# A change to a kernel

A Trainium2 kernel in raw Bass. Each change is traced through the code before it is run; then its result is given, and at the end why.

## The inputs

From the reference program:

~~~python
kernel_name = 'mk_seq_postln_d1_jaxref_r4_32d902'
_drawn_inputs = setup_inputs
def setup_inputs(seed: int=0):
    np.random.seed(seed)
    _w = jnp.asarray
    def _L0_attn_setup():
        import jax, jax.numpy as jnp
        import numpy as np
        B, N, D_IN, D_OUT, HEADS = (4, 1024, 256, 256, 16)
        D_HEAD = D_OUT // HEADS
        key = jax.random.key(seed)
        ks = jax.random.split(key, 5)
        x = jax.random.normal(ks[0], (B, N, D_IN), dtype=jnp.float32)
        s_in = 1.0 / np.sqrt(D_IN)
        s_out = 1.0 / np.sqrt(D_OUT)
        Wq = jax.random.normal(ks[1], (D_IN, D_OUT), dtype=jnp.float32) * s_in
        Wk = jax.random.normal(ks[2], (D_IN, D_OUT), dtype=jnp.float32) * s_in
        Wv = jax.random.normal(ks[3], (D_IN, D_OUT), dtype=jnp.float32) * s_in
        Wo = jax.random.normal(ks[4], (D_OUT, D_OUT), dtype=jnp.float32) * s_out
        bo = jnp.zeros((D_OUT,), dtype=jnp.float32)
        return {'x': x, 'Wq': Wq, 'Wk': Wk, 'Wv': Wv, 'Wo': Wo, 'bo': bo}
    _L0_attn_in = _L0_attn_setup()
    def _L0_ffn_setup():
        import jax, jax.numpy as jnp
        import numpy as np
        TOP_K = 2
        CAP_FACTOR = 1.25
        def _gelu(x):
            return 0.5 * x * (1.0 + jnp.tanh(jnp.sqrt(2.0 / jnp.pi) * (x + 0.044715 * x ** 3)))
        key = jax.random.key(seed)
        ks = jax.random.split(key, 6)
        B, S, D, F, E = (4, 512, 256, 1024, 8)
        return {'hidden_states': jax.random.normal(ks[0], (B, S, D), dtype=jnp.float32), 'wr': jax.random.normal(ks[1], (E, D), dtype=jnp.float32) * 0.02, 'w1': jax.random.normal(ks[2], (E, D, F), dtype=jnp.float32) * 0.02, 'b1': jnp.zeros((E, F), dtype=jnp.float32), 'w2': jax.random.normal(ks[3], (E, F, D), dtype=jnp.float32) * 0.02, 'b2': jnp.zeros((E, D), dtype=jnp.float32)}
    _L0_ffn_in = _L0_ffn_setup()
    _d = {'L0_attn_x': _L0_attn_in['x'], 'L0_attn_Wq': _L0_attn_in['Wq'], 'L0_attn_Wk': _L0_attn_in['Wk'], 'L0_attn_Wv': _L0_attn_in['Wv'], 'L0_attn_Wo': _L0_attn_in['Wo'], 'L0_attn_bo': _L0_attn_in['bo'], 'L0_ffn_wr': _L0_ffn_in['wr'], 'L0_ffn_w1': _L0_ffn_in['w1'], 'L0_ffn_b1': _L0_ffn_in['b1'], 'L0_ffn_w2': _L0_ffn_in['w2'], 'L0_ffn_b2': _L0_ffn_in['b2']}
    _x0 = _d['L0_attn_x']
    _d['L0_attn_x'] = jax.random.normal(jax.random.fold_in(jax.random.key(seed), 1), (16, 1024, 256), dtype=_x0.dtype)
    del _x0
    return _d
def setup_inputs(seed=0):
    import zlib
    import numpy as np
    out = dict(_drawn_inputs(seed))
    spreads = {'L0_attn_bo': (0.0, 0.1), 'L0_ffn_b1': (0.0, 0.306), 'L0_ffn_b2': (0.0, 0.1)}
    factors = {'L0_attn_Wq': 8.0, 'L0_attn_Wk': 8.0, 'L0_attn_Wv': 8.0, 'L0_attn_Wo': 8.0}
    for name, (base, spread) in spreads.items():
        noise = np.random.default_rng([zlib.crc32(name.encode()), seed]).standard_normal(out[name].shape)
        drawn = base * np.exp(spread * noise) if base else spread * noise
        out[name] = jnp.asarray(drawn.astype(out[name].dtype))
    for name, factor in factors.items():
        out[name] = (out[name] * factor).astype(out[name].dtype)
    return out
~~~

## The kernel

This version passes the check below. Parts that the changes do not touch are left out, as marked.

~~~python
import numpy as np
import concourse.bass as bass
from concourse import mybir
from contextlib import ExitStack
def build(nc, x, x_t, wq, wk, wv_t, wo, wo_t, bo, bo_t, wr_t, w1, b1_t, w2, b2, out):
    F = mybir.dt.float32
    R = mybir.dt.float32r
    I = mybir.dt.int32
    ALU = mybir.AluOpType
    ACT = mybir.ActivationFunctionType
    X = mybir.AxisListType.X
    NB, N, D = x.shape
    E, _, FF = w1.shape
    P = 128
    T = NB * N
    TILES = N // P
    PAIRS = TILES // 2
    DK = D // P
    FT = FF // P
    CAP = max(8, int(T * 2 // E * 1.25))
    SLOTS = E * CAP
    TCOLS = SLOTS // P
    BLK = 256
    UNITS = 4
    BT = BLK // P
    BLOCKS = CAP // BLK
    HEADS = 16
    CTX_SCALE = 1.0 / float(np.sqrt(D // HEADS)) / D
    EPS = 1e-5
    DROPPED = float(2 ** 23)
# ... lines 31 to 33 left out
    x1_dram = nc.dram_tensor("x1_rows", (T + BLK, D), F, kind="Internal").ap()
    EW = 4
    table_dram = nc.dram_tensor("slot_table", (SLOTS, EW), I, kind="Internal").ap()
# ... lines 37 to 39 left out
    table_rows = table_dram.rearrange("(p c) w -> p (c w)", p=P)
    outer = ExitStack()
    with outer:
        def sem(name):
            return outer.enter_context(nc.semaphore(name))
        def sems(name, n):
            return [sem(f"{name}{i}") for i in range(n)]
        apart = sem("apart")
        def wait_apart(eng, which, value):
            eng.wait_ge(which, value)
            eng.sem_inc(apart, 1)
        def keep(name, shape, dt=F):
            return outer.enter_context(nc.sbuf_tensor(name, shape, dt))
        ident = keep("ident", [P, P])
# ... lines 54 to 62 left out
        def load_expert(sp, e):
            sp.dma_start(w_raw[:, 0:W1].rearrange("p (k f) -> p k f", k=DK),
                         w1[e, :, :].rearrange("(k p) f -> p k f", p=P)).then_inc(w_loaded, 16)
            sp.dma_start(w_raw[:, W1:2 * W1].rearrange("p (k d) -> p k d", k=FT),
                         w2[e, :, :].rearrange("(k p) d -> p k d", p=P)).then_inc(w_loaded, 16)
        with ExitStack() as phase:
            def sb(name, shape, dt=F):
                return phase.enter_context(nc.sbuf_tensor(name, shape, dt))
            def ps(name, shape):
                return phase.enter_context(nc.psum_tensor(name, shape, F))
            DX = D + E
# ... lines 74 to 173 left out
            def batches(eng, body, peeled=1):
                for pair in range(peeled):
                    for u in range(2):
                        body(pair, u, pair == 0 and u == 0, False)
                with eng.Fori(peeled, NB // 2 - 1) as pair:
                    for u in range(2):
                        body(pair, u, False, False)
                for u in range(2):
                    body(NB // 2 - 1, u, False, u == 1)
            block_a = phase.enter_context(nc.Block())
            @block_a.sync
            def _(sp):
                def load_xt(b, k):
                    sp.dma_start(xt_raw[:, k * N:(k + 1) * N], xt_rows[b][:, k, :]).then_inc(xt_loaded, 16)
                def load_x(b, u, j):
                    two = slice(2 * j, 2 * j + 2)
                    sp.dma_start(x_raw[u][:, two, 0:D], x_rows[b].rearrange("p (t d) -> p t d", d=D)[:, two, :]).then_inc(x_loaded[u], 16)
                def column_chunks(w):
                    return w.rearrange("(k p) d -> p k d", p=P)
# ... lines 193 to 212 left out
                sp.wait_ge(pads_made, 2)
                sp.dma_start(table_rows, pad_entries[:, :, :].rearrange("p c w -> p (c w)")).then_inc(pads_stored, 16)
                for t in range(BT):
                    sp.dma_start(x1_dram[T + t * P:T + (t + 1) * P, :], zero_rows[:, :]).then_inc(pads_stored, 16)
                load_expert(sp, 0)
                sp.dma_start(b1_sb[:, :], b1_t).then_inc(bias_loaded, 16)
# ... lines 219 to 221 left out
                def rows_half(b, half):
                    return b.rearrange("p (t d) -> p t d", d=D)[:, half * TILES // 2:(half + 1) * TILES // 2, :]
                def store_alone(b, half):
                    sp.wait_ge(alone_done, 2 * b + half + 1)
                    sp.dma_start(rows_half(out_store[b], half), alone[:, half * TILES // 2:(half + 1) * TILES // 2, :]).then_inc(alone_stored, 16)
                def store_x1(b, u, half):
                    sp.wait_ge(x1_done, 2 * b + half + 1)
                    sp.dma_start(rows_half(x1_store[b], half), x1_sb[u][:, half * TILES // 2:(half + 1) * TILES // 2, 0:D]).then_inc(x1_stored[u], 16)
                def body(pair, u, x_left=True, xt_left=True, second=False):
                    b = pair * 2 + u
                    if x_left:
# ... lines 233 to 266 left out
            def _(pool):
                count = [0]
                def made(ins):
                    count[0] += 1
                    ins.then_inc(const_step, 1)
                    pool.wait_ge(const_step, count[0])
# ... lines 273 to 286 left out
                made(nc.gpsimd.tensor_copy(slot_next[:, :], slot_base[:, :]))
                made(nc.gpsimd.tensor_scalar(slot_end[:, :], slot_base[:, :], float(CAP), None, ALU.add))
                nc.gpsimd.memset(minus_half[:, :], -0.5).then_inc(consts_made, 1)
                nc.gpsimd.memset(zero_rows[:, :], 0.0).then_inc(pads_made, 1)
# ... lines 291 to 294 left out
                def norm_chain(b):
                    if not (isinstance(b, int) and b == 0):
                        pool.wait_ge(x1_done, 2 * b)
                    wait_apart(pool, mean_done, b + 1)
                    nc.gpsimd.tensor_scalar(rstd[:, :], mean_var[:, :, 1], EPS, None, ALU.add).then_inc(norm_step, 1)
                    pool.wait_ge(norm_step, 3 * b + 1)
                    nc.gpsimd.tensor_tensor(rstd[:, :], rstd[:, :], minus_half[:, :], ALU.pow).then_inc(norm_step, 1)
                    pool.wait_ge(norm_step, 3 * b + 2)
                    nc.gpsimd.tensor_tensor(nshift[:, :], mean_var[:, :, 0], rstd[:, :], ALU.mult).then_inc(norm_step, 1)
                    wait_apart(pool, norm_step, 3 * b + 3)
                    nc.gpsimd.tensor_scalar(nshift[:, :], nshift[:, :], -1.0, None, ALU.mult).then_inc(norm_ready, 1)
                def norm_again(b, u):
                    if not (isinstance(b, int) and b < 2):
                        pool.wait_ge(alone_done, 2 * b - 2)
                    nc.gpsimd.tensor_tensor(again[u][:, :], mean_var[:, :, 1], rstd[:, :], ALU.mult).then_inc(again_step, 1)
                    pool.wait_ge(again_step, 3 * b + 1)
                    nc.gpsimd.tensor_tensor(again[u][:, :], again[u][:, :], rstd[:, :], ALU.mult).then_inc(again_step, 1)
                    wait_apart(pool, again_step, 3 * b + 2)
                    nc.gpsimd.tensor_scalar(again[u][:, :], again[u][:, :], EPS, None, ALU.add).then_inc(again_step, 1)
                    pool.wait_ge(again_step, 3 * b + 3)
                    nc.gpsimd.tensor_tensor(again[u][:, :], again[u][:, :], minus_half[:, :], ALU.pow).then_inc(again_done, 1)
                def scatter(b, u):
                    wait_apart(pool, slots_ready, b + 1)
                    for t in range(TILES):
                        for c in range(2):
                            pool.indirect_dma_start(
                                out=table_dram, out_offset=bass.IndirectOffsetOnAxis(ap=where[u][:, c, t:t + 1], axis=0),
                                in_=entry[u][:, c, t, :], in_offset=None,
                                bounds_check=SLOTS - 1, oob_is_err=False).then_inc(entries_written[u], 16)
                pool.wait_ge(pads_stored, 16 * (1 + BT))
                def body(pair, u, first, last):
                    b = pair * 2 + u
                    if not first:
                        norm_chain(b - 1)
                        norm_again(b - 1, 1 - u)
                        scatter(b - 1, 1 - u)
                batches(pool, body, peeled=2)
                norm_chain(NB - 1)
                norm_again(NB - 1, 1)
                scatter(NB - 1, 1)
                for u in range(2):
                    pool.wait_ge(entries_written[u], 16 * 2 * TILES * (NB // 2))
            @block_a.scalar
            def _(act):
                def split_xt_hi(b, u, first=False):
                    act.wait_ge(xt_loaded, 32 * (b + 1))
                    if not first:
                        act.wait_ge(k_ready, PAIRS * (b - 1))
                    nc.scalar.activation(xt_hi[u], xt_raw[:, :], ACT.Copy).then_inc(xt_hi_done, 1)
                def k_softmax(b, u, o):
                    act.wait_ge(k_max_done, DK * b + o + 1)
                    nc.scalar.activation(k_exp[:, o, :], k_ps[:, :], ACT.Exp, bias=nk_max[:, u, o:o + 1],
                                         accum_out=zk[:, u, o:o + 1]).then_inc(k_exp_done, 1)
                def q_softmax(b, u, j, x_free=None):
                    act.wait_ge(q_max_done, PAIRS * b + j + 1)
                    for t in (2 * j, 2 * j + 1):
                        nc.scalar.activation(q_exp[u][:, t, :], q_ps[:, t % 2, 0:D], ACT.Exp,
                                             bias=nq_max[:, u, t:t + 1], accum_out=zq[:, u, t:t + 1]).then_inc(q_exp_done, 1)
                    if x_free is not None:
                        act.wait_ge(r_done, x_free)
                    nc.scalar.activation(x_raw[u][:, 2 * j:2 * j + 2, D:DX], q_ps[:, :, D:DX], ACT.Copy).then_inc(lx_done, 1)
                def normalize(b, u, half):
                    if half == 0:
                        act.wait_ge(norm_ready, b + 1)
                    for t in range(half * TILES // 2, (half + 1) * TILES // 2):
                        ins = nc.scalar.activation(x1_sb[u][:, t, 0:D], x1_sb[u][:, t, 0:D], ACT.Identity,
                                                   bias=nshift[:, t:t + 1], scale=rstd[:, t:t + 1])
                    ins.then_inc(x1_done, 1)
                def renormalize(b, u):
                    act.wait_ge(again_done, b + 1)
                    if not (isinstance(b, int) and b == 0):
                        act.wait_ge(alone_stored, 32 * b)
                    for half in range(2):
                        for t in range(half * TILES // 2, (half + 1) * TILES // 2):
                            ins = nc.scalar.activation(alone[:, t, :], x1_sb[u][:, t, 0:D], ACT.Copy, scale=again[u][:, t:t + 1])
                        ins.then_inc(alone_done, 1)
                def gate_exp(b):
                    act.wait_ge(gap_ready, b + 1)
                    nc.scalar.activation(gap_exp[:, :], gap[:, :], ACT.Exp).then_inc(gap_exp_done, 1)
# ... lines 374 to 380 left out
                def split_weights_hi(half):
                    if half == 0:
                        act.wait_ge(w_loaded, 32)
                        act.wait_ge(k_ready, PAIRS * NB)
                    nc.scalar.activation(w_hi[0][:, half * W1:(half + 1) * W1], w_raw[:, half * W1:(half + 1) * W1],
                                         ACT.Copy).then_inc(w_hi_done, 1)
                def body(pair, u, first, last):
                    b = pair * 2 + u
                    more = not last
                    split_next = not (isinstance(pair, int) and pair == NB // 2 - 1)
                    def kt_out(j):
                        act.wait_ge(kt_ready, PAIRS * b + j + 1)
                        if j >= 2:
                            act.wait_ge(kt_used, PAIRS * b + j - 1)
                        elif not first:
                            act.wait_ge(kt_used, PAIRS * b)
                        nc.scalar.activation(kt[:, j % 2, :], t_ps[:, j % 2, :], ACT.Copy).then_inc(kt_done, 1)
                    def qt(j):
                        act.wait_ge(qt_ready, PAIRS * b + j + 1)
                        if j >= 2:
                            act.wait_ge(o_ready, TILES * b + 2 * j - 2)
                        elif not first:
                            act.wait_ge(o_ready, TILES * b - 2 + 2 * j)
                        nc.scalar.activation(qt_hi[:, j % 2, :], t_ps[:, j % 2, :], ACT.Copy).then_inc(qt_hi_done, 1)
# ... lines 405 to 454 left out
            def _(dve):
                V = nc.vector
# ... lines 457 to 468 left out
                def split_xt_lo(b, u):
                    dve.wait_ge(xt_hi_done, b + 1)
                    V.tensor_tensor(xt_lo[u], xt_raw[:, :], xt_hi[u].bitcast(F), ALU.subtract).then_inc(xt_lo_done, 1)
# ... lines 472 to 478 left out
                def k_maximum(b, u, o):
                    dve.wait_ge(k_ready, PAIRS * b + 2 * o + 2)
                    V.reduce_max(nk_max[:, u, o:o + 1], k_ps[:, :], X, negate=True).then_inc(k_max_done, 1)
                def q_maximum(b, u, j):
                    dve.wait_ge(q_ready, PAIRS * b + j + 1)
                    V.reduce_max(nq_max[:, u, 2 * j:2 * j + 2], q_ps[:, :, 0:D], X, negate=True).then_inc(q_max_done, 1)
                for j in range(PAIRS):
                    if j == 1:
# ... lines 487 to 501 left out
                ROUTE_STEPS = 25
                def router(b, u, state):
                    logit = x1_sb[u][:, :, D:DX]
                    def step(ins):
                        ins.then_inc(route_step, 1)
                        state["k"] += 1
                        dve.wait_ge(route_step, ROUTE_STEPS * b + state["k"])
# ... lines 509 to 523 left out
                    def scale_gap():
                        dve.wait_ge(norm_ready, b + 1)
                        V.tensor_tensor(gap[:, :], gap[:, :], rstd[:, :], ALU.mult).then_inc(gap_ready, 1)
                    def ranked():
                        dve.wait_ge(rank_ready, b + 1)
                        step(V.tensor_tensor(slot[:, :, :], rank_ps, over_tiles(slot_next[:, :]), ALU.add))
                        V.tensor_tensor(slot_next[:, :], slot_next[:, :], total_ps, ALU.add)
                    def place():
                        step(V.tensor_tensor(late[:, :, :], slot[:, :, :], over_tiles(slot_end[:, :]), ALU.is_ge))
                        step(V.scalar_tensor_tensor(slot[:, :, :], late[:, :, :], DROPPED, slot[:, :, :], ALU.mult, ALU.add))
# ... lines 534 to 554 left out
                    def gates():
                        gate = entry[u][:, :, :, 2].bitcast(F)
                        dve.wait_ge(gap_exp_done, b + 1)
                        step(V.tensor_scalar(gate_sum[:, :], gap_exp[:, :], 1.0, None, ALU.add))
                        step(V.reciprocal(gate[:, 0, :], gate_sum[:, :]))
                        V.tensor_tensor(gate[:, 1, :], gap_exp[:, :], gate[:, 0, :], ALU.mult).then_inc(slots_ready, 1)
                        assert state["k"] == ROUTE_STEPS, state["k"]
                    return choose, scale_gap, ranked, place, address, gates
                def split_weights_lo(half):
                    part = slice(half * W1, (half + 1) * W1)
                    dve.wait_ge(w_hi_done, half + 1)
                    V.tensor_tensor(w_lo[0][:, part], w_raw[:, part], w_hi[0][:, part].bitcast(F), ALU.subtract).then_inc(w_split, 1)
                def statistics(b, u):
                    for t in range(TILES):
                        V.bn_stats(stats[:, t, :], x1_sb[u][:, t, 0:D]).then_inc(stats_done, 1)
                    if not (isinstance(b, int) and b == 0):
                        dve.wait_ge(again_done, b)
                    wait_apart(dve, stats_done, TILES * (b + 1))
                    for t in range(TILES):
                        ins = V.bn_aggr(mean_var[:, t, :], stats[:, t, :])
                    ins.then_inc(mean_done, 1)
                def body(pair, u, first, last):
                    b = pair * 2 + u
                    prev = pair if u == 1 else pair - 1
# ... lines 579 to 596 left out
                    dve.wait_ge(z_done, 3 * b + 2)
                    V.tensor_scalar(rzk[:, :], rzk[:, :], CTX_SCALE, None, ALU.mult).then_inc(z_done, 1)
                    if not first:
                        scale_gap()
# ... lines 601 to 620 left out
                    def qt(j):
                        dve.wait_ge(qt_hi_done, PAIRS * b + j + 1)
                        V.tensor_tensor(qt_lo[:, j % 2, :], t_ps[:, j % 2, :], qt_hi[:, j % 2, :].bitcast(F),
                                        ALU.subtract).then_inc(qt_lo_done, 1)
                    def residual(j):
                        if j == 0:
                            dve.wait_ge(lx_done, PAIRS * (b + 1))
                            if not (isinstance(pair, int) and pair == 0):
                                dve.wait_ge(x1_stored[u], 32 * pair)
                                dve.wait_ge(alone_done, 2 * b - 2)
                        for t in (2 * j, 2 * j + 1):
                            dve.wait_ge(o_ready, TILES * b + t + 1)
                            V.scalar_tensor_tensor(x1_sb[u][:, t, :], y_at[t % 2], rzq[:, t:t + 1], x_raw[u][:, t, :],
                                                   ALU.mult, ALU.add).then_inc(r_done, 1)
# ... lines 635 to 663 left out
                def plan_next(ins):
                    nonlocal steps
                    ins.then_inc(plan_step, 1)
                    steps += 1
                    dve.wait_ge(plan_step, steps)
# ... lines 669 to 680 left out
            def _(pe):
                def product(dst, a, b, start, stop):
                    nc.tensor.matmul(dst, a[0], b[0], start=start, stop=False)
                    nc.tensor.matmul(dst, a[0], b[1], start=False, stop=False)
                    return nc.tensor.matmul(dst, a[1], b[0], start=False, stop=stop)
# ... lines 686 to 690 left out
                def k_logits(b, u, j, start_of_all=False):
                    o, h = j // 2, j % 2
                    if h == 0 and not (start_of_all and o == 0):
                        pe.wait_ge(k_exp_done, DK * b + o)
                    for i in range(3 * DK):
                        k, part = i // 3, i % 3
                        w = (wk_hi, wk_hi, wk_lo)[part]
                        v = (xt_hi, xt_lo, xt_hi)[part][u]
                        ins = nc.tensor.matmul(k_ps[:, h * 512:(h + 1) * 512], w[:, k, o * P:(o + 1) * P],
                                               v[:, k * N + h * 512:k * N + (h + 1) * 512], start=(i == 0), stop=(i == 3 * DK - 1))
                    ins.then_inc(k_ready, 1)
                def q_logits(b, u, j, start_of_all=False):
                    if j == 0:
                        pe.wait_ge(xt_lo_done, b + 1)
                    if not (start_of_all and j == 0):
                        pe.wait_ge(lx_done, PAIRS * b + j)
                    for i in range(2):
                        t = 2 * j + i
                        for k in range(DK):
                            c = k * N + t * P
                            ins = product(q_ps[:, i, 0:DX], (xt_hi[u][:, c:c + P], xt_lo[u][:, c:c + P]),
                                          (wq_hi[:, k, :], wq_lo[:, k, :]), k == 0, k == DK - 1)
                    ins.then_inc(q_ready, 1)
                def rank(b):
                    pe.wait_ge(mask_ready, b + 1)
                    nc.tensor.matmul(total_ps, ones_r[:, :], mask_sum[:, :], start=True, stop=True)
                    nc.tensor.matmul(rank_ps, tri_r[:, :], mask_sum[:, :].rearrange("p (a e) -> p a e", a=1).broadcast_to([P, TILES, E]),
                                     start=True, stop=False)
                    for t in range(TILES - 1):
                        ins = nc.tensor.matmul(rank_ps[:, t + 1:TILES, :], ident_r[:, :],
                                               mask[:, t:t + 1, :].broadcast_to([P, TILES - 1 - t, E]),
                                               start=False, stop=(t == TILES - 2))
                    ins.then_inc(rank_ready, 1)
                def body(pair, u, first, last):
                    b = pair * 2 + u
                    more = not last
# ... lines 727 to 780 left out
                    def maps():
                        pe.wait_ge(g_lo_done, b + 1)
                        for o in range(DK):
                            for i in range(DK):
                                ins = product(m_ps[o], (g_hi[:, i, o * P:(o + 1) * P], g_lo[:, i, o * P:(o + 1) * P]),
                                              (wvo_hi[:, i, :], wvo_lo[:, i, :]), i == 0, i == DK - 1)
                        ins.then_inc(m_ready, 1)
                    def q_next(j):
                        if more:
                            q_logits(b + 1, 1 - u, j)
                    def k_next(j):
                        if more:
                            k_logits(b + 1, 1 - u, j)
# ... lines 794 to 833 left out
                for i in range(DK):
                    for o in range(DK):
                        ins = nc.tensor.matmul(m_ps[i], wv_in[:, o, i * P:(i + 1) * P], wo_in[:, o, :],
                                               start=(o == 0), stop=(o == DK - 1))
                ins.then_inc(wvo_ready, 1)
# ... lines 839 to 841 left out
        with ExitStack() as phase:
            def sb(name, shape, dt=F):
                return phase.enter_context(nc.sbuf_tensor(name, shape, dt))
            def ps(name, shape):
                return phase.enter_context(nc.psum_tensor(name, shape, F))
            w_hi[1] = sb("w_hi1", [P, 2 * DK * FF], R)
            w_lo[1] = sb("w_lo1", [P, 2 * DK * FF], R)
            table_in = sb("table_in", [P, TCOLS, EW], I)
            table = sb("table", [P, BT + TCOLS + 2 * BT, EW], I)
            pick_idx, base_idx, put_idx = (sb(f"{n}_idx", [P, BT], I) for n in ("pick", "base", "put"))
            gate = sb("gate", [P, BT, 2])
            part = sb("part", [P, BT])
# ... lines 854 to 856 left out
            sb("spare", [P, 32])
            rows = sb("rows", [P, BT, D])
            xt_hi, xt_lo = sb("bt_hi", [P, DK, BLK], R), sb("bt_lo", [P, DK, BLK], R)
            h_hi = sb("h_hi", [P, UNITS, 2 * BLK], R)
            h_lo = sb("h_lo", [P, UNITS, 2 * BLK], R)
            b2_sb = sb("b2_sb", [P, E * D])
            y_raw = sb("y_raw", [P, BT, D])
            y = sb("y", [P, BT, D])
            x1_next = sb("x1_next", [P, BT, D])
            base = sb("base", [P, BT, D])
            h_ps = ps("h_ps", [P, UNITS, 2 * BLK])
            y_ps = ps("y_ps", [P, BT, D])
            t_ps = ps("tb_ps", [P, 2 * BLK])
            table_loaded, table_padded = sem("table_loaded"), sem("table_padded")
            idx_ready, gathered = sem("idx_ready"), sem("gathered")
            put_done, put_ready = sem("put_done"), sem("put_ready")
            next_done, base_done, base_loaded = sem("next_done"), sem("base_done"), sem("base_loaded")
            var_done, root_done = sem("var_done"), sem("root_done")
            sum_step, pick_ready, base_ready, gate_ready = sem("sum_step"), sem("pick_ready"), sem("base_ready"), sem("gate_ready")
            xt_ready, bt_hi_done, bt_lo_done = sem("xt_ready"), sem("bt_hi_done"), sem("bt_lo_done")
            h_ready, gelu_done, h_hi_done, h_lo_done, h_used = (
                sem("h_ready"), sem("gelu_done"), sem("h_hi_done"), sem("h_lo_done"), sem("h_used"))
            y_raw_done, y_done, b2_loaded = sem("y_raw_done"), sem("y_done"), sem("b2_loaded")
            STEPS = 6
            block_b = phase.enter_context(nc.Block())
            def blocks_of(eng, e):
                return (eng.value_load(plan[0:1, bass.ds(e, 1)], min_val=5, max_val=BLOCKS),
                        eng.value_load(plan[0:1, bass.ds(e + E, 1)], min_val=0, max_val=(E - 1) * BLOCKS))
            def all_blocks(eng):
                return eng.value_load(plan[0:1, 2 * E:2 * E + 1], min_val=5 * E, max_val=E * BLOCKS)
            def experts(eng, body, between=None, first_body=None):
                with eng.Fori(0, E // 2) as half:
                    for eu in range(2):
                        if between is not None:
                            between(half, eu)
                        blocks, before = blocks_of(eng, half * 2 + eu)
                        if first_body is not None:
                            first_body(before, half * 2 + eu, eu)
                        with eng.Fori(0 if first_body is None else 1, blocks) as block:
                            body(before + block, half * 2 + eu, eu)
            def column(n, w):
                return table[:, bass.ds(n * BT, BT), w]
            @block_b.sync
            def _(sp):
                sp.dma_start(table_in[:, :, :].rearrange("p c w -> p (c w)"), table_rows).then_inc(table_loaded, 16)
                sp.dma_start(b2_sb[:, :], b2.rearrange("(a e) d -> a (e d)", a=1).broadcast_to([P, E * D])).then_inc(b2_loaded, 16)
                with sp.Fori(0, E - 1) as e:
                    sp.wait_ge(w_split, 2 + 8 * 2 * e)
                    load_expert(sp, e + 1)
            @block_b.gpsimd
            def _(pool):
                G = nc.gpsimd
                G.memset(table[:, 0:BT, :], 0).then_inc(table_padded, 1)
                G.memset(table[:, BT + TCOLS:, :], 0).then_inc(table_padded, 1)
                G.memset(minus_half[:, :], -0.5).then_inc(table_padded, 1)
                pool.wait_ge(table_padded, 3)
                for w in range(2):
                    G.iota(table[:, 0:BT, w], pattern=[[P, BT]], base=T, channel_multiplier=1).then_inc(table_padded, 1)
                    G.iota(table[:, BT + TCOLS:, w].rearrange("p (a t) -> p a t", t=BT), pattern=[[0, 2], [P, BT]], base=T, channel_multiplier=1).then_inc(table_padded, 1)
                pool.wait_ge(table_padded, 7)
                pool.wait_ge(table_loaded, 16)
                EC = CAP // P
                G.tensor_copy(table[:, BT:BT + EC, :], table_in[:, 0:EC, :]).then_inc(table_padded, 1)
                pool.wait_ge(table_padded, 8)
                def gather(n):
                    pool.wait_ge(next_done, n)
                    wait_apart(pool, pick_ready, n + 1)
                    for t in range(BT):
                        pool.indirect_dma_start(
                            out=rows[:, t, :], out_offset=None, in_=x1_dram,
                            in_offset=bass.IndirectOffsetOnAxis(ap=pick_idx[:, t:t + 1], axis=0)).then_inc(gathered, 16)
                def root(n):
                    pool.wait_ge(var_done, n + 1)
                    G.tensor_tensor(rstd[:, :], rstd[:, :], minus_half[:, :], ALU.pow).then_inc(root_done, 1)
                def take_up_sums(n):
                    pool.wait_ge(base_done, n + 1)
                    wait_apart(pool, base_ready, n + 1)
                    for t in range(BT):
                        pool.indirect_dma_start(
                            out=base[:, t, :], out_offset=None, in_=out_dram,
                            in_offset=bass.IndirectOffsetOnAxis(ap=base_idx[:, t:t + 1], axis=0),
                            bounds_check=T - 1, oob_is_err=False).then_inc(base_loaded, 16)
                def put(n):
                    wait_apart(pool, y_done, n + 1)
                    for t in range(BT):
                        pool.indirect_dma_start(
                            out=out_dram, out_offset=bass.IndirectOffsetOnAxis(ap=put_idx[:, t:t + 1], axis=0),
                            in_=y[:, t, :], in_offset=None,
                            bounds_check=T - 1, oob_is_err=False).then_inc(put_done, 16)
                G.tensor_copy(put_idx[:, :], table[:, 0:BT, 0]).then_inc(table_padded, 1)
                G.tensor_copy(pick_idx[:, :], table[:, BT:2 * BT, 0]).then_inc(pick_ready, 1)
                pool.wait_ge(y_raw_done, 1)
                wait_apart(pool, table_padded, 9)
                pool.indirect_dma_start(
                    out=out_dram, out_offset=bass.IndirectOffsetOnAxis(ap=put_idx[:, 0:1], axis=0),
                    in_=y_raw[:, 0, :], in_offset=None,
                    bounds_check=T - 1, oob_is_err=False).then_inc(put_done, 16)
                wait_apart(pool, pick_ready, 1)
                for t in range(BT):
                    pool.indirect_dma_start(
                        out=rows[:, t, :], out_offset=None, in_=x1_dram,
                        in_offset=bass.IndirectOffsetOnAxis(ap=pick_idx[:, t:t + 1], axis=0)).then_inc(gathered, 16)
                for e in range(1, E):
                    before = pool.value_load(plan[0:1, E + e:E + e + 1], min_val=5 * e, max_val=e * BLOCKS)
                    G.tensor_copy(table[:, bass.ds(before * BT + BT, EC), :],
                                  table_in[:, e * EC:(e + 1) * EC, :]).then_inc(table_padded, 1)
                    pool.wait_ge(table_padded, 9 + e)
                def first_body(n, e, eu):
                    gather(n + 1)
                    root(n)
                    put(n)
                    pool.wait_ge(put_done, 16 * BT * (n + 1) + 16)
                    take_up_sums(n)
                def body(n, e, eu):
                    gather(n + 1)
                    root(n)
                    take_up_sums(n)
                    put(n)
# ... lines 975 to 978 left out
                pool.wait_ge(put_done, 16 * BT * (total + 1) + 16)
                pool.wait_ge(gathered, 16 * BT * (total + 1))
            @block_b.scalar
            def _(act):
                def split_hi(n):
                    act.wait_ge(xt_ready, n + 1)
                    nc.scalar.activation(xt_hi[:, :, :].rearrange("p k n -> p (k n)"), t_ps[:, :], ACT.Copy).then_inc(bt_hi_done, 1)
                def lay_base(n):
                    act.wait_ge(sum_step, STEPS * n + 1)
                    act.wait_ge(next_done, n + 1)
                    nc.scalar.activation(base[:, :, :], x1_next[:, :, :], ACT.Copy).then_inc(base_done, 1)
                def keep_rows(n):
                    if not (isinstance(n, int) and n == 0):
                        act.wait_ge(base_done, n)
                    act.wait_ge(gathered, 16 * BT * (n + 1))
                    nc.scalar.activation(x1_next[:, :, :], rows[:, :, :], ACT.Copy).then_inc(next_done, 1)
                split_hi(0)
                keep_rows(0)
                def body(n, e, eu, late_base=0):
                    for g in range(UNITS):
                        wait_apart(act, h_ready, n * UNITS + g + 1)
                        for i in range(2):
                            half = h_ps[:, g, i * BLK:(i + 1) * BLK]
                            nc.scalar.activation(half, half, ACT.Gelu_apprx_tanh,
                                                 bias=b1_sb[:, bass.ds(e * FT + 2 * g + i, 1)]).then_inc(gelu_done, 1)
                        act.wait_ge(gelu_done, n * FT + 2 * g + 2)
                        nc.scalar.activation(h_hi[:, g, :], h_ps[:, g, :], ACT.Copy).then_inc(h_hi_done, 1)
                        if g == late_base:
                            lay_base(n)
                    split_hi(n + 1)
                    keep_rows(n + 1)
                with act.Fori(0, E // 2) as half:
                    for eu in range(2):
                        e = half * 2 + eu
                        blocks, before = blocks_of(act, e)
                        body(before, e, eu)
                        body(before + 1, e, eu, 2)
                        with act.Fori(2, blocks) as block:
                            body(before + block, e, eu)
            @block_b.vector
            def _(dve):
                V = nc.vector
                V.memset(base[:, :, :], 0.0)
                V.memset(y_raw[:, :, :], 0.0).then_inc(y_raw_done, 1)
                def split_lo(n):
                    dve.wait_ge(bt_hi_done, n + 1)
                    V.tensor_tensor(xt_lo[:, :, :].rearrange("p k n -> p (k n)"), t_ps[:, :],
                                    xt_hi[:, :, :].rearrange("p k n -> p (k n)").bitcast(F), ALU.subtract).then_inc(bt_lo_done, 1)
                def pick(n):
                    V.tensor_copy(pick_idx[:, :], column(n + 1, 0)).then_inc(pick_ready, 1)
                def gates(n):
                    V.tensor_copy(gate[:, :, :], table[:, bass.ds(n * BT, BT), 2:4].bitcast(F)).then_inc(gate_ready, 1)
                    dve.wait_ge(gate_ready, n + 1)
                    V.tensor_scalar(part[:, :], gate[:, :, 1], -1.0, 1.0, ALU.mult, ALU.add).then_inc(put_ready, 1)
                def add_up(n):
                    dve.wait_ge(y_raw_done, n + 1)
                    dve.wait_ge(put_ready, n + 1)
                    if not (isinstance(n, int) and n == 0):
                        dve.wait_ge(base_loaded, 16 * BT * n)
                    for t in range(BT):
                        ins = V.scalar_tensor_tensor(y_raw[:, t, :], y_raw[:, t, :], gate[:, t, 0:1], base[:, t, :],
                                                     ALU.mult, ALU.add)
                    ins.then_inc(sum_step, 1)
                def base_of(n):
                    V.tensor_copy(base_idx[:, :], column(n + 1, 1)).then_inc(base_ready, 1)
                def spread(n):
                    dve.wait_ge(sum_step, STEPS * n + 1)
                    for t in range(BT):
                        ins = V.bn_stats(stats[:, t, :], y_raw[:, t, :])
                    ins.then_inc(sum_step, 1)
                    wait_apart(dve, sum_step, STEPS * n + 2)
                    for t in range(BT):
                        ins = V.bn_aggr(mean_var[:, t, :], stats[:, t, :])
                    ins.then_inc(sum_step, 1)
                    dve.wait_ge(sum_step, STEPS * n + 3)
                    V.tensor_scalar(rstd[:, :], mean_var[:, :, 1], EPS, None, ALU.add).then_inc(var_done, 1)
                    V.tensor_tensor(mean[:, :], mean_var[:, :, 0], gate[:, :, 1], ALU.mult).then_inc(sum_step, 1)
                def factors(n):
                    dve.wait_ge(root_done, n + 1)
                    V.tensor_tensor(rstd[:, :], rstd[:, :], gate[:, :, 1], ALU.mult).then_inc(sum_step, 1)
                    dve.wait_ge(sum_step, STEPS * n + 5)
                    V.tensor_tensor(rstd[:, :], rstd[:, :], part[:, :], ALU.add).then_inc(sum_step, 1)
                def finish_rows(n):
                    dve.wait_ge(sum_step, STEPS * n + 6)
                    wait_apart(dve, put_done, 16 * BT * n + 16)
                    V.tensor_copy(put_idx[:, :], column(n, 0))
                    for t in range(BT):
                        ins = V.tensor_scalar(y[:, t, :], y_raw[:, t, :], mean[:, t:t + 1], rstd[:, t:t + 1], ALU.subtract, ALU.mult)
                    ins.then_inc(y_done, 1)
                split_lo(0)
                dve.wait_ge(b2_loaded, 16)
                dve.wait_ge(table_padded, 9 + E - 1)
                pick(1)
                gates(0)
                CH = 2 * DK * FF // 8
                def body(n, e, eu, turn=None, split=False):
                    late = turn == 1
                    if not late:
# ... lines 1077 to 1079 left out
                    for g in range(UNITS):
                        dve.wait_ge(h_hi_done, n * UNITS + g + 1)
                        V.tensor_tensor(h_lo[:, g, :], h_ps[:, g, :], h_hi[:, g, :].bitcast(F), ALU.subtract).then_inc(h_lo_done, 1)
                        if late and g == 1:
                            add_up(n)
# ... lines 1085 to 1102 left out
                    wait_apart(dve, h_used, (n + 1) * UNITS)
                    V.tensor_tensor(y_raw[:, :, :], y_ps[:, :, :],
                                    b2_sb[:, bass.ds(e * D, D)].rearrange("p (a d) -> p a d", a=1).broadcast_to([P, BT, D]),
                                    ALU.add).then_inc(y_raw_done, 1)
                def expert(half, eu, last):
                    e = half * 2 + eu
                    blocks, before = blocks_of(dve, e)
                    for turn in range(4):
                        body(before + turn, e, eu, turn, not last)
                    with dve.Fori(4, blocks) as block:
                        body(before + block, e, eu)
# ... lines 1114 to 1116 left out
                expert(E // 2 - 1, 0, False)
                expert(E // 2 - 1, 1, True)
                total = all_blocks(dve)
                add_up(total)
                spread(total)
                factors(total)
                finish_rows(total)
            @block_b.tensor
            def _(pe):
                def transpose_rows(n):
                    pe.wait_ge(gathered, 16 * BT * (n + 1))
                    for k in range(DK):
                        for t in range(BT):
                            c = k * BLK + t * P
                            ins = nc.tensor.transpose(t_ps[:, c:c + P], rows[:, t, k * P:(k + 1) * P], ident[:, :])
                    ins.then_inc(xt_ready, 1)
                transpose_rows(0)
                def between(half, eu):
                    wait_apart(pe, w_split, 2 + 16 * (half * 2 + eu))
                def body(n, e, eu):
                    def up(g):
                        if g == 0:
                            pe.wait_ge(bt_lo_done, n + 1)
                        for f in (2 * g, 2 * g + 1):
                            for i in range(3 * DK):
                                k, part = i // 3, i % 3
                                w = (w_hi, w_hi, w_lo)[part][eu]
                                v = (xt_hi, xt_lo, xt_hi)[part]
                                c = k * FF + f * P
                                ins = nc.tensor.matmul(h_ps[:, g, (f % 2) * BLK:(f % 2 + 1) * BLK], w[:, c:c + P], v[:, k, :],
                                                       start=(i == 0), stop=(i == 3 * DK - 1))
                        ins.then_inc(h_ready, 1)
                    def down(g):
                        pe.wait_ge(h_lo_done, n * UNITS + g + 1)
                        if g == 0:
                            pe.wait_ge(y_raw_done, n + 1)
                        for f in (2 * g, 2 * g + 1):
                            c = W1 + f * D
                            for t in range(BT):
                                h = (f % 2) * BLK + t * P
                                for part in range(3):
                                    w = (w_hi, w_hi, w_lo)[part][eu]
                                    v = (h_hi, h_lo, h_hi)[part]
                                    ins = nc.tensor.matmul(y_ps[:, t, :], v[:, g, h:h + P], w[:, c:c + D],
                                                           start=(f == 0 and t == 0 and part == 0),
                                                           stop=(f == FT - 1 and t == BT - 1 and part == 2),
                                                           skip_group_check=True)
                        ins.then_inc(h_used, 1)
                    up(0)
                    up(1)
                    up(2)
                    up(3)
                    down(0)
                    transpose_rows(n + 1)
                    down(1)
                    down(2)
                    down(3)
                experts(pe, body, between)
def kernel(L0_attn_x, L0_attn_Wq, L0_attn_Wk, L0_attn_Wv, L0_attn_Wo, L0_attn_bo,
# ... lines 1176 to 1179 left out
    NB, N, D = x.shape
    P, TILES = 128, N // 128
    E, FF = L0_ffn_b1.shape
# ... lines 1183 to 1194 left out
    args = [nc.dram_tensor(f"in_{n}", a.shape, mybir.dt.from_np(a.dtype), kind="ExternalInput").ap() for n, a in arrays.items()]
    out = nc.dram_tensor("out", (NB, N, D), mybir.dt.float32, kind="ExternalOutput").ap()
# ... lines 1197 to 1200 left out
~~~

## The check

Each version is built for the chip and then run in the instruction-level simulator with its race detector on. The run must end, and the outputs must be finite and agree with the reference within bounds. A version can fail by a data race, a semaphore race, a deadlock, NaN or inf, wrong values, a read of memory that it has not written, or a refusal by the build. The simulator fills memory that was never written with NaN and refuses most reads of bytes that still belong to an earlier tile.

## Change 1, to the kernel above

~~~diff
--- before.py
+++ after.py
@@ -313,9 +313,9 @@
                     nc.gpsimd.tensor_scalar(again[u][:, :], again[u][:, :], EPS, None, ALU.add).then_inc(again_step, 1)
                     pool.wait_ge(again_step, 3 * b + 3)
                     nc.gpsimd.tensor_tensor(again[u][:, :], again[u][:, :], minus_half[:, :], ALU.pow).then_inc(again_done, 1)
-                def scatter(b, u):
+                def scatter(b, u, tiles=range(TILES)):
                     wait_apart(pool, slots_ready, b + 1)
-                    for t in range(TILES):
+                    for t in tiles:
                         for c in range(2):
                             pool.indirect_dma_start(
                                 out=table_dram, out_offset=bass.IndirectOffsetOnAxis(ap=where[u][:, c, t:t + 1], axis=0),
@@ -327,10 +327,11 @@
                     if not first:
                         norm_chain(b - 1)
                         norm_again(b - 1, 1 - u)
-                        scatter(b - 1, 1 - u)
+                        scatter(b - 1, 1 - u, range(TILES - 1 if last else TILES))
                 batches(pool, body, peeled=2)
                 norm_chain(NB - 1)
                 norm_again(NB - 1, 1)
+                scatter(NB - 2, 0, [TILES - 1])
                 scatter(NB - 1, 1)
                 for u in range(2):
                     pool.wait_ge(entries_written[u], 16 * 2 * TILES * (NB // 2))
@@ -867,7 +868,7 @@
             h_ps = ps("h_ps", [P, UNITS, 2 * BLK])
             y_ps = ps("y_ps", [P, BT, D])
             t_ps = ps("tb_ps", [P, 2 * BLK])
-            table_loaded, table_padded = sem("table_loaded"), sem("table_padded")
+            table_loaded, tables_loaded, table_padded = sem("table_loaded"), sem("tables_loaded"), sem("table_padded")
             idx_ready, gathered = sem("idx_ready"), sem("gathered")
             put_done, put_ready = sem("put_done"), sem("put_ready")
             next_done, base_done, base_loaded = sem("next_done"), sem("base_done"), sem("base_loaded")
@@ -878,6 +879,8 @@
                 sem("h_ready"), sem("gelu_done"), sem("h_hi_done"), sem("h_lo_done"), sem("h_used"))
             y_raw_done, y_done, b2_loaded = sem("y_raw_done"), sem("y_done"), sem("b2_loaded")
             STEPS = 6
+            WARM = 24
+            EC = CAP // P
             block_b = phase.enter_context(nc.Block())
             def blocks_of(eng, e):
                 return (eng.value_load(plan[0:1, bass.ds(e, 1)], min_val=5, max_val=BLOCKS),
@@ -898,7 +901,10 @@
                 return table[:, bass.ds(n * BT, BT), w]
             @block_b.sync
             def _(sp):
-                sp.dma_start(table_in[:, :, :].rearrange("p c w -> p (c w)"), table_rows).then_inc(table_loaded, 16)
+                flat_table = table_in[:, :, :].rearrange("p c w -> p (c w)")
+                first = EC * EW
+                sp.dma_start(flat_table[:, 0:first], table_rows[:, 0:first]).then_inc(table_loaded, 16)
+                sp.dma_start(flat_table[:, first:], table_rows[:, first:]).then_inc(tables_loaded, 16)
                 sp.dma_start(b2_sb[:, :], b2.rearrange("(a e) d -> a (e d)", a=1).broadcast_to([P, E * D])).then_inc(b2_loaded, 16)
                 with sp.Fori(0, E - 1) as e:
                     sp.wait_ge(w_split, 2 + 8 * 2 * e)
@@ -906,6 +912,11 @@
             @block_b.gpsimd
             def _(pool):
                 G = nc.gpsimd
+                pool.wait_ge(table_loaded, 16)
+                for t in range(BT):
+                    pool.indirect_dma_start(
+                        out=rows[:, t, :], out_offset=None, in_=x1_dram,
+                        in_offset=bass.IndirectOffsetOnAxis(ap=table_in[:, t, 0:1], axis=0)).then_inc(gathered, 16)
                 G.memset(table[:, 0:BT, :], 0).then_inc(table_padded, 1)
                 G.memset(table[:, BT + TCOLS:, :], 0).then_inc(table_padded, 1)
                 G.memset(minus_half[:, :], -0.5).then_inc(table_padded, 1)
@@ -914,13 +925,11 @@
                     G.iota(table[:, 0:BT, w], pattern=[[P, BT]], base=T, channel_multiplier=1).then_inc(table_padded, 1)
                     G.iota(table[:, BT + TCOLS:, w].rearrange("p (a t) -> p a t", t=BT), pattern=[[0, 2], [P, BT]], base=T, channel_multiplier=1).then_inc(table_padded, 1)
                 pool.wait_ge(table_padded, 7)
-                pool.wait_ge(table_loaded, 16)
-                EC = CAP // P
                 G.tensor_copy(table[:, BT:BT + EC, :], table_in[:, 0:EC, :]).then_inc(table_padded, 1)
                 pool.wait_ge(table_padded, 8)
                 def gather(n):
                     pool.wait_ge(next_done, n)
-                    wait_apart(pool, pick_ready, n + 1)
+                    wait_apart(pool, pick_ready, n)
                     for t in range(BT):
                         pool.indirect_dma_start(
                             out=rows[:, t, :], out_offset=None, in_=x1_dram,
@@ -944,18 +953,13 @@
                             in_=y[:, t, :], in_offset=None,
                             bounds_check=T - 1, oob_is_err=False).then_inc(put_done, 16)
                 G.tensor_copy(put_idx[:, :], table[:, 0:BT, 0]).then_inc(table_padded, 1)
-                G.tensor_copy(pick_idx[:, :], table[:, BT:2 * BT, 0]).then_inc(pick_ready, 1)
                 pool.wait_ge(y_raw_done, 1)
                 wait_apart(pool, table_padded, 9)
                 pool.indirect_dma_start(
                     out=out_dram, out_offset=bass.IndirectOffsetOnAxis(ap=put_idx[:, 0:1], axis=0),
-                    in_=y_raw[:, 0, :], in_offset=None,
+                    in_=y[:, 0, :], in_offset=None,
                     bounds_check=T - 1, oob_is_err=False).then_inc(put_done, 16)
-                wait_apart(pool, pick_ready, 1)
-                for t in range(BT):
-                    pool.indirect_dma_start(
-                        out=rows[:, t, :], out_offset=None, in_=x1_dram,
-                        in_offset=bass.IndirectOffsetOnAxis(ap=pick_idx[:, t:t + 1], axis=0)).then_inc(gathered, 16)
+                pool.wait_ge(tables_loaded, 16)
                 for e in range(1, E):
                     before = pool.value_load(plan[0:1, E + e:E + e + 1], min_val=5 * e, max_val=e * BLOCKS)
                     G.tensor_copy(table[:, bass.ds(before * BT + BT, EC), :],
@@ -1019,6 +1023,7 @@
             def _(dve):
                 V = nc.vector
                 V.memset(base[:, :, :], 0.0)
+                V.memset(y[:, :, :], 0.0)
                 V.memset(y_raw[:, :, :], 0.0).then_inc(y_raw_done, 1)
                 def split_lo(n):
                     dve.wait_ge(bt_hi_done, n + 1)
@@ -1130,6 +1135,8 @@
                             c = k * BLK + t * P
                             ins = nc.tensor.transpose(t_ps[:, c:c + P], rows[:, t, k * P:(k + 1) * P], ident[:, :])
                     ins.then_inc(xt_ready, 1)
+                for i in range(WARM):
+                    nc.tensor.matmul(h_ps[:, 0, 0:P], ident[:, :], ident[:, :], start=True, stop=True)
                 transpose_rows(0)
                 def between(half, eu):
                     wait_apart(pe, w_split, 2 + 16 * (half * 2 + eu))
~~~

### Trace

1. The hunks in order.
 - `scatter` gains `tiles`. `body` passes `range(7)` when `last`, and `scatter(NB - 2, 0, [TILES - 1])` is added. Touched: `where[0]`, `entry[0]`, `entries_written[0]`, `slots_ready`.
 - New semaphore `tables_loaded`; `WARM = 24`; `EC` moves to an outer scope.
 - The sync queue splits the load of `table_in` at column `EC * EW`.
 - The gather of block 0 moves to the head of the pool queue and takes its indices from `table_in[:, t, 0:1]`.
 - The `table_loaded` wait moves up with it, and `gather(n)` waits for `pick_ready` n instead of n + 1.
 - The pool copy into `pick_idx` goes, the opening put reads `y`, and a `tables_loaded` wait precedes the copies of experts 1 to 7.
 - The vector queue gets `V.memset(y)`.
 - The tensor queue gets 24 matmuls into `h_ps[:, 0, 0:P]`.

2. Sizes. NB = 16 and N = 1024, so T = 16384, TILES = 8, CAP = 5120, EC = 40, SLOTS = 40960, TCOLS = 320, BT = 2. `first` = 160 words of 1280 per partition. The two slices are 0:160 and 160:1280, with equal shapes on both sides and no gap.

3. Scatter counts. With `peeled=2`, `batches` runs pairs 0 and 1, a loop over pairs 2 to 6, and then pair 7. `last` is true only for pair 7, u = 1, where b = 15, so the shortened call is scatter(14, 0) over tiles 0 to 6. The added call does tile 7 of the same batch and buffer. Each full batch adds 16·2·8 = 256. Buffer 0 gets 7·256 + 224 + 32 = 2048, and the final wait asks 16·16·8 = 2048. Buffer 1 is unchanged at 2048.

4. Could `where[0]` or `entry[0]` be overwritten before the delayed tile is read? Their next user would be batch 16, which does not exist; batch 15 uses index 1. The body of `address` is not printed, but a reuse guard for batch 14 can ask at most for batches 0 to 12, or 7·256 = 1792, which are issued in full. The extra wait is `slots_ready` ≥ 15, already met by the first part.

5. Could the delay form a cycle? Between the two parts pool runs norm_chain(15), which waits for `x1_done` 30 and `mean_done` 16, and norm_again(15), which waits for `alone_done` 28. These come from normalisation of batch 14 and earlier and from statistics of 15. `norm_ready` 15 and `again_done` 15 were posted before the shortened scatter. No printed producer needs the missing 32 counts, and only pool's closing wait needs 2048. The closing wait still stands before the end of block A.

6. The early gather. Old indices were `pick_idx` = `table[:, 2:4, 0]`, copied from `table_in[:, 0:2, 0]`. New ones are `table_in[:, t, 0:1]` for t = 0, 1: the same int32 values, shape [128, 1], the same form as `where[u][:, c, t:t + 1]`. The bytes are words 0 and 4, inside the first DMA's 0:160. `table_loaded` is incremented by that DMA alone, and the wait is for the full 16. The Trainium skill's DMA page says the full increment means that the data has landed, so the read is ordered.

7. That wait is a plain `wait_ge`, while every other printed indirect DMA follows a `wait_apart`. Does the order need the extra increment? `wait_apart` waits and then increments `apart`, on which no printed line waits. The plain wait orders the same queue just as well. What the builder does with a wait directly before an indirect DMA is not printed, so a small doubt about acceptance stays.

8. Does `rows` or `x1_dram` become ready only later than the new position? `x1_dram` is written by block A. Block B's sync and pool code before the old gather has no wait on `x1_stored` or `alone_stored`, so the old gather drew that order from the end of block A too. The lines that end sync's part of A are not shown. At the head of block B nothing else has touched `rows`, and its first readers, `transpose_rows(0)` and `keep_rows(0)`, wait for `gathered` 32, which these two DMAs supply.

9. `pick_ready`. Formerly pool gave 1 and `pick(1)` made 2, and gather(1) waited for 2. Now `pick(1)` makes 1 and gather(1) waits for 1. For gather(2) the threshold is 2, the second vector pick; at the last block, gather(total) waits for total. Each threshold fell by exactly the one removed increment. The old semaphore had two incrementing engines and the new one has only vector. Later picks sit in partly left-out `body`; their guard against gathers in flight is untouched, since `gathered` counts remain 32 per block.

10. `pick_idx` itself: the first writer is now `pick(1)`, reading `column(2, 0)`, after `table_padded` 16. The first reader is gather(1), after `pick_ready` 1. Nothing reads it before it is written.

11. `table_padded`: 3 memsets, 4 iotas (7), copy of expert 0 (8), `put_idx` (9), seven copies (16). The removed pool copy incremented `pick_ready` only, so the waits at 7, 8, 9, 9 + e and 16 hold. Expert 0's copy reads columns 0:40, from the first DMA, after `table_loaded`. Experts 1 to 7 read 40:320 after `tables_loaded` 16. Sync issues that load with no wait before it.

12. The opening put. Its source is now `y[:, 0, :]`. Who writes it first? `V.memset(y)` precedes `V.memset(y_raw)`, whose completion posts `y_raw_done` 1, and pool waits for it. The memory page states that the VectorE queue is strict FIFO, and `put_idx` in `finish_rows` is likewise published by a later instruction's increment. Indices are T + p or above with `bounds_check=T - 1`, so nothing lands in `out`.

13. When is `y` next written? `finish_rows(0)` waits for `put_done` ≥ 16, which is this very DMA. For n = 1 the wait is 48 = 16 + 32, and the first body's wait in pool is likewise 32(n + 1) + 16. Taking `y_raw` out as the DMA's source only removes a hazard on `y_raw`.

14. Warm matmuls. `ident` is fp32 in SBUF, kept from phase A and already used by the transposes. Output is [128, 128] fp32, 512 bytes in the 2 KiB bank of unit 0. Each has start and stop set. Do stale sums reach the result? `up(0)` begins both halves with `start=(i == 0)`, which overwrites. ACT reads `h_ps` only after `h_ready` 1, posted by `up(0)`. The PSUM page says PE matmuls complete in program order, so no other engine meets that bank early.

15. Start of block B for cycles: sync loads freely, pool waits for table part 1, then for `y_raw_done` from vector's three unguarded memsets, then for table part 2. Vector's `split_lo(0)` waits through ACT and PE on `gathered` 32, issued before any of pool's other waits. No ring forms. One semaphore is added and no SBUF.

16. Weighing: no race, lost count or unwritten read appears in the printed lines. The riskiest new access is the opening put's read of `y`, closed by `V.memset(y_raw[:, :, :], 0.0).then_inc(y_raw_done, 1)` behind the `y` memset on one FIFO engine. Next comes the early index read, closed by `pool.wait_ge(table_loaded, 16)`. The forecast is a pass, with residual doubt on the builder and the unseen lines.

Verdict before the run: it passes the check (chance of passing: 87 in 100).

### Result

The version passed the check. It also gave the right result on a Trainium2 chip.

## Why change 1 passed

A near version failed with a semaphore race:

~~~text
SemaphoreRace: Pool (I-4641) waits for semaphore $169 table_loaded >= 16, which can be met by SP (I-4614) (incremented it to 16) and also by SP (I-4615) (incremented it to 32): on hardware the wait may pass after either.
~~~

From that version to this one:

~~~diff
--- before.py
+++ after.py
@@ -328,10 +328,10 @@
                         norm_chain(b - 1)
                         norm_again(b - 1, 1 - u)
-                        scatter(b - 1, 1 - u, range(TILES - 2 if last else TILES))
+                        scatter(b - 1, 1 - u, range(TILES - 1 if last else TILES))
                 batches(pool, body, peeled=2)
                 norm_chain(NB - 1)
-                scatter(NB - 2, 0, range(TILES - 2, TILES))
+                norm_again(NB - 1, 1)
+                scatter(NB - 2, 0, [TILES - 1])
                 scatter(NB - 1, 1)
-                norm_again(NB - 1, 1)
                 for u in range(2):
                     pool.wait_ge(entries_written[u], 16 * 2 * TILES * (NB // 2))
@@ -869,5 +869,5 @@
             y_ps = ps("y_ps", [P, BT, D])
             t_ps = ps("tb_ps", [P, 2 * BLK])
-            table_loaded, table_padded = sem("table_loaded"), sem("table_padded")
+            table_loaded, tables_loaded, table_padded = sem("table_loaded"), sem("tables_loaded"), sem("table_padded")
             idx_ready, gathered = sem("idx_ready"), sem("gathered")
             put_done, put_ready = sem("put_done"), sem("put_ready")
@@ -905,5 +905,5 @@
                 first = EC * EW
                 sp.dma_start(flat_table[:, 0:first], table_rows[:, 0:first]).then_inc(table_loaded, 16)
-                sp.dma_start(flat_table[:, first:], table_rows[:, first:]).then_inc(table_loaded, 16)
+                sp.dma_start(flat_table[:, first:], table_rows[:, first:]).then_inc(tables_loaded, 16)
                 sp.dma_start(b2_sb[:, :], b2.rearrange("(a e) d -> a (e d)", a=1).broadcast_to([P, E * D])).then_inc(b2_loaded, 16)
                 with sp.Fori(0, E - 1) as e:
@@ -958,7 +958,7 @@
                 pool.indirect_dma_start(
                     out=out_dram, out_offset=bass.IndirectOffsetOnAxis(ap=put_idx[:, 0:1], axis=0),
-                    in_=y_raw[:, 0, :], in_offset=None,
+                    in_=y[:, 0, :], in_offset=None,
                     bounds_check=T - 1, oob_is_err=False).then_inc(put_done, 16)
-                pool.wait_ge(table_loaded, 32)
+                pool.wait_ge(tables_loaded, 16)
                 for e in range(1, E):
                     before = pool.value_load(plan[0:1, E + e:E + e + 1], min_val=5 * e, max_val=e * BLOCKS)
@@ -1024,4 +1024,5 @@
                 V = nc.vector
                 V.memset(base[:, :, :], 0.0)
+                V.memset(y[:, :, :], 0.0)
                 V.memset(y_raw[:, :, :], 0.0).then_inc(y_raw_done, 1)
                 def split_lo(n):
~~~

The place most easily broken is the early gather. It takes `ap=table_in[:, t, 0:1]` straight from SBUF after only `pool.wait_ge(table_loaded, 16)`, while sync has two loads of `table_in` in flight with no wait between them.

What holds it is that the second load ends in `.then_inc(tables_loaded, 16)`. `table_loaded` then has one increment in all, so 16 means that words 0 to 159 have landed. Words 160 to 1279 are read only after `pool.wait_ge(tables_loaded, 16)`.

The near version put both loads on `table_loaded` and waited for 16, then 32. Its message names that semaphore, Pool's wait for 16, and two SP increments, to 16 and to 32, either of which can meet it. I-4614 and I-4615 are likely the two `table_in` loads.

The rule comes from the message and from the Trainium skill's DMA page. Two DMAs in flight on one semaphore can fill a count together, and their writes are not ordered among themselves, so a wait for the first one alone needs a semaphore of its own. A wait for the total of 32 would be sound. The wait for 16 is not: the gather could use indices that have not landed (not run on a chip).

The opening put's new source `y` is kept right by `V.memset(y[:, :, :], 0.0)`, placed before the memset that posts `y_raw_done`.

The trace in hindsight. The forecast was right. Step 6 decided it: `table_loaded` is "incremented by that DMA alone", and the wait asks for the full 16; step 11 adds the separate `tables_loaded` 16. Recounted: 1792 + 224 + 32 = 2048 for `entries_written[0]`, 9 + 7 = 16 for `table_padded`, 32 + 16 = 48 for `put_done` at n = 1.

Step 4 rested partly on the left-out `address`, and steps 8 and 9 on unprinted ends of block A and of vector's `body`. The pass settles step 7's doubt: the builder and the check accept a plain `wait_ge` before an indirect DMA.

To carry over. When one load is split into two DMAs so that a reader can start after the first, check that no wait for the first part's count uses a semaphore that the second DMA also increments while both are in flight.
